# A change to a kernel

A Trainium2 kernel in Tile. Each change is traced through the code before it is run; then its result is given, and at the end why.

## The inputs

The reference program's inputs, by name, type and shape:

~~~text
x: float32 [8, 256, 512]
ctx_2048: float32 [8, 256, 512]
L0_xattn_Wq: float32 [512, 512]
L0_xattn_Wk: float32 [128, 512]
L0_xattn_Wv: float32 [128, 512]
L0_xattn_Wfc: float32 [512, 512]
L0_xattn_bfc: float32 [512]
L0_ffn_gate_w: float32 [32, 512]
L0_ffn_Wg: float32 [32, 512, 192]
L0_ffn_Wu: float32 [32, 512, 192]
L0_ffn_Wd: float32 [32, 192, 512]
L0_ffn_cWg: float32 [16, 512, 128]
L0_ffn_cWu: float32 [16, 512, 128]
L0_ffn_cWd: float32 [16, 128, 512]
~~~

## The kernel

This version passes the check below. Parts that the changes do not touch are left out, as marked.

~~~python
from functools import partial
from contextlib import ExitStack, nullcontext
import concourse.bass as bass
import concourse.tile as tile
from concourse import mybir
from concourse.ap import dram_disjoint_views
from concourse.masks import make_identity
from concourse._compat import with_exitstack
F32 = mybir.dt.float32
I32 = mybir.dt.int32
U32 = mybir.dt.uint32
AF = mybir.ActivationFunctionType
ALU = mybir.AluOpType
AX = mybir.AxisListType
P = 128
B, S, E = 8, 256, 512
HEADS, GROUPS, HD = 32, 8, 16
NT = B * S // P
KC = E // P
NE, NCH, TOPK = 32, 16, 4
SMALL_SCALE = 0.05
LN_EPS = 1e-5
AHEAD, AHEAD_OF = 2, B - 2
CAPS = [352] + [320] * 3 + [304] * 4 + [288] * 4 + [272] * 5 + [256] * 2 + [240] * 6
CAPS += [224] * 3 + [208, 192, 160, 128]
RANKS = [len(CAPS) - 1, len(CAPS) - 2] + list(range(len(CAPS) - 2))
SHARES = [CAPS[r] for r in RANKS]
NS = (max(CAPS) + P - 1) // P
HALF, QUARTER = P // 2, P // 4
WARM = 24
MAXT = B * S
NO_ONE = NS * P
class InOrder:
    def __init__(self, tc, engine):
        self.tc, self.engine, self.last = tc, engine, None
    def __getattr__(self, name):
        instruction = getattr(self.engine, name)
        def issue(*args, **kwargs):
            this = instruction(*args, **kwargs)
            if self.last is not None:
                self.tc.add_manual_dep(
                    this.ins, self.last.ins.name,
                    mybir.DependencyInfo(mybir.DependencyClass.NoSync, mybir.DependencyReason.SCHED_ONLY),
                    reason="its slot comes later",
                )
            self.last = this
            return this
        return issue
@with_exitstack
def xattn_moe(ctx: ExitStack, tc, x, ctxT, wqT, wkT, wvT, wfcT, bfc, gateT, wx, ws, out):
    nc = tc.nc
    pe, dve, act = (InOrder(tc, e) for e in (nc.tensor, nc.vector, nc.scalar))
    const = ctx.enter_context(tc.tile_pool(name="const", bufs=1))
    small = ctx.enter_context(tc.tile_pool(name="small", bufs=4))
    xn_all = nc.dram_tensor("xn_all", (B * S + NO_ONE, E), F32, kind="Internal").ap()
    lists = nc.dram_tensor("lists", (NE * MAXT, 2), F32, kind="Internal").ap()
    tbl_i = nc.dram_tensor("tbl_i", (P, 2), I32, kind="Internal").ap()
    tbl_f = nc.dram_tensor("tbl_f", (P, 1), F32, kind="Internal").ap()
    list_views = dram_disjoint_views(lists, NT * TOPK)
    ident = const.tile([P, P], F32, tag="ident", name="ident")
    make_identity(nc, ident)
    ones = const.tile([P, P], F32, tag="ones", name="ones")
    dve.memset(ones, 1.0)
    taken = const.tile([P, NE], F32, tag="taken", name="taken")
    dve.memset(taken, 0.0)
    block = const.tile([P, 2], F32, tag="block", name="block")
    free = const.tile([P, 2], F32, tag="free", name="free")
# ... lines 68 to 71 left out
    mhalf = const.tile([P, 1], F32, tag="mhalf", name="mhalf")
    nc.gpsimd.memset(mhalf, -0.5)
    gate_sb = const.tile([P, KC, NE], F32, tag="gate", name="gate_sb")
    fills = []
    def counting(name, n, step, per_partition, base=0):
        i = const.tile([P, n], I32, tag=f"{name}_i", name=f"{name}_i")
        nc.gpsimd.iota(i, [[step, n]], base=base, channel_multiplier=per_partition)
        f = const.tile([P, n], F32, tag=f"{name}_f", name=f"{name}_f")
        fills.append(lambda: dve.tensor_copy(f, i))
        return i, f
    token_i = const.tile([P, NT], I32, tag="token", name="token_i")
    nc.gpsimd.iota(token_i, [[P, NT]], base=NO_ONE, channel_multiplier=1)
    _, part_f = counting("part", 1, 0, 1)
    _, col_f = counting("col", P, 1, 0)
    iota_e = col_f[:, :NE]
    _, base_f = counting("base", NE, MAXT, 0)
    _, edge_f = counting("edge", MAXT // P, P, 0)
    earlier = const.tile([P, P], F32, tag="earlier", name="earlier")
    fills.append(lambda: dve.tensor_scalar(earlier, col_f, part_f, None, ALU.is_gt))
    nothing = const.tile([P, E], F32, tag="nothing", name="nothing")
    ys = ctx.enter_context(tc.tile_pool(name="ys", bufs=1))
    ls = ctx.enter_context(tc.tile_pool(name="ls", bufs=6))
    no_one = const.tile([NE, NO_ONE, 2], F32, tag="no_one", name="no_one")
    caps = const.tile([P, NE], F32, tag="caps", name="caps")
    units = [
        [const.tile([P, NS * P], F32, tag=f"{n}{i}", name=f"{n}{i}") for n in "atb"]
        for i in range(2)
    ]
    def fill():
        for f in fills:
            f()
        for i in range(NE):
            if i == 0 or CAPS[i] != CAPS[i - 1]:
                nc.gpsimd.memset(caps[:, i:], float(CAPS[i]))
        for u in units[0] + units[1]:
            nc.gpsimd.memset(u, 0.0)
    def fill_blanks():
        dve.memset(nothing, 0.0)
        dve.memset(no_one, 0.0)
        nc.gpsimd.iota(
            no_one[:, :, 0].bitcast(I32), [[1, NO_ONE]], base=0, channel_multiplier=0
        )
    with ExitStack() as att:
        a6 = att.enter_context(tc.tile_pool(name="a6", bufs=6))
        aq = att.enter_context(tc.tile_pool(name="aq", bufs=3))
        a2 = att.enter_context(tc.tile_pool(name="a2", bufs=2))
        a3 = att.enter_context(tc.tile_pool(name="a3", bufs=3))
        aw = att.enter_context(tc.tile_pool(name="aw", bufs=1))
        bw = att.enter_context(tc.tile_pool(name="bw", bufs=1))
        b3 = att.enter_context(tc.tile_pool(name="b3", bufs=3))
        b2 = att.enter_context(tc.tile_pool(name="b2", bufs=2))
        ax = att.enter_context(tc.tile_pool(name="ax", bufs=8))
        ps_s = att.enter_context(tc.tile_pool(name="ps_s", bufs=1, space=bass.MemoryType.PSUM))
        ps_t = att.enter_context(tc.tile_pool(name="ps_t", bufs=1, space=bass.MemoryType.PSUM))
        ps_m = att.enter_context(tc.tile_pool(name="ps_m", bufs=4, space=bass.MemoryType.PSUM))
        acc = {}
        def statistics(src, n):
            st = small.tile([P, 6], F32, tag="st", name=f"st{n}")
            latest["seen"] = dve.bn_stats(st, src)
            mv = small.tile([P, 2], F32, tag="mv", name=f"mv{n}")
            dve.bn_aggr(mv, st)
            ve = small.tile([P, 1], F32, tag="ve", name=f"ve{n}")
            dve.tensor_scalar(ve, mv[:, 1:2], LN_EPS, None, ALU.add)
            rstd = small.tile([P, 1], F32, tag="rstd", name=f"rstd{n}")
            latest["rstd"] = nc.gpsimd.tensor_tensor(rstd, ve, mhalf, ALU.pow)
            return mv, rstd
        def scaled(dst, src, of):
            mv, rstd = of
            latest["scaled"] = dve.tensor_scalar(
                dst, src, mv[:, 0:1], rstd, ALU.subtract, ALU.mult
            )
        later = []
        def hold(load):
            if passed:
                tc.add_manual_dep(
                    load.ins, passed[-1].ins.name,
                    mybir.DependencyInfo(mybir.DependencyClass.Sync, mybir.DependencyReason.DATA),
                    reason="earlier loads go first",
                )
        passed, latest = [], {}
        def load_x(b):
            for t in (2 * b, 2 * b + 1):
                acc[t] = ax.tile([P, E], F32, tag="acc", name=f"acc{t}")
                hold(nc.sync.dma_start(out=acc[t], in_=x[t * P : (t + 1) * P, :]))
        def load_ctx(b, queue=nc.sync):
            t = b3.tile([P, KC, S], F32, tag="ctx", name=f"ctx_{b}")
            latest["load"] = queue.dma_start(
                out=t, in_=ctxT[b].rearrange("p (kc n) -> p kc n", kc=KC)
            )
            return t
        wq_sb = bw.tile([P, KC, E], F32, tag="wq", name="wq_sb")
        wk_sb = bw.tile([P, KC, P], F32, tag="wk", name="wk_sb")
        wv_sb = bw.tile([P, KC, P], F32, tag="wv", name="wv_sb")
        wfc_sb = aw.tile([P, KC, E], F32, tag="wfc", name="wfc_sb")
        bfc_sb = aw.tile([P, E], F32, tag="bfc", name="bfc_sb")
        for t, queue in ((0, nc.sync), (1, nc.scalar)):
            acc[t] = ax.tile([P, E], F32, tag="acc", name=f"acc{t}")
# ... lines 169 to 172 left out
        with tc.issue_after(latest["load"].ins):
            act.activation(small.tile([P, 1], F32, tag="warm", name="warm"), ones[:, :1], AF.Exp)
        pm = ps_m.tile([P, KC, P], F32, tag="pm", name="pm_warm")
        for i in range(WARM):
            pe.transpose(pm[:, i % KC, :], ident, ident)
        mixers = [aw.tile([P, 2, GROUPS, 32], F32, tag=f"va{i}", name=f"va{i}") for i in range(3)]
        def clear_values():
            clear = nc.gpsimd.memset(mixers[0], 0.0)
            tc.add_manual_dep(
# ... lines 182 to 207 left out
        def norm(t):
            xns[t] = b2.tile([P, E], F32, tag=f"xn{t % 2}", name=f"xn_{t}")
            of = statistics(acc[t], f"a{t}")
            def scale():
                scaled(xns[t], acc[t], of)
                nc.gpsimd.tensor_tensor(acc[t], acc[t], bfc_sb, ALU.add)
            later.append(scale)
        def project(b):
            xT = b2.tile([P, KC, S], F32, tag="xT", name=f"xT_{b}")
            qT = [aq.tile([P, KC, S], F32, tag=f"qT{r}", name=f"qT_{b}_{r}") for r in range(2)]
            kT = a2.tile([P, 2, S], F32, tag="kT", name=f"kT_{b}")
            k1 = b3.tile([P, 2, S], F32, tag="k1", name=f"k1_{b}")
# ... lines 220 to 222 left out
            def turn_x(i):
                t = 2 * b + i
                pm = ps_m.tile([P, KC, P], F32, tag="pm", name=f"pmx_{t}")
                for c in range(KC):
                    pe.transpose(pm[:, c, :], xns[t][:, c * P : (c + 1) * P], ident)
                (dve.tensor_copy if t == 1 else act.copy)(xT[:, :, i * P : (i + 1) * P], pm)
            def keys():
                pm = ps_m.tile([P, S], F32, tag="pm", name=f"pmk_{b}")
# ... lines 231 to 238 left out
                def bare():
                    for r in range(2):
                        act.activation(kT[:, r, :], pm, AF.Copy, scale=block[:, r : r + 1])
                def with_ones():
                    act.activation(
                        k1[:, 0, :], pm, AF.Identity, scale=block[:, 0:1], bias=free[:, 0:1]
                    )
                    dve.tensor_scalar(
                        k1[:, 1, :], pm, block[:, 1:2], free[:, 1:2], ALU.mult, ALU.add
                    )
# ... lines 249 to 253 left out
            def values():
                pm = ps_m.tile([P, 2, P], F32, tag="pm", name=f"pmv_{b}")
                for i in range(2):
                    for kc in range(KC):
                        pe.matmul(
                            pm[:, i, :],
                            lhsT=c_sb[:, kc, i * P : (i + 1) * P],
                            rhs=wv_sb[:, kc, :],
                            start=(kc == 0),
                            stop=(kc == KC - 1),
                        )
                act.copy(v[:, :, :, :HD], pm.rearrange("p i (g d) -> p i g d", d=HD))
            def queries(c):
                pm = ps_m.tile([P, S], F32, tag="pm", name=f"pmq_{b}_{c}")
                for kc in range(KC):
                    pe.matmul(
                        pm,
                        lhsT=wq_sb[:, kc, c * P : (c + 1) * P],
                        rhs=xT[:, kc, :],
                        start=(kc == 0),
                        stop=(kc == KC - 1),
                    )
                for r in range(2):
                    act.activation(qT[r][:, c, :], pm, AF.Copy, scale=1.0 / HD**0.5)
# ... lines 278 to 283 left out
        def scores(k, i):
# ... lines 285 to 287 left out
            if i == 0:
                maxima[k] = a2.tile([P, 2, 2, 2, 4], F32, tag="mx", name=f"mx_{k}")
            home = ps_t if 8 * k + i < LAG and i % 2 else ps_s
            sc = home.tile([P, 2, 2, S], F32, tag="st" if home is ps_t else "sc", name=f"sc_{k}_{i}")
# ... lines 292 to 305 left out
        def shift(k):
# ... lines 307 to 309 left out
            pm = ps_m.tile([16, 2, P], F32, tag="pm", name=f"pmn_{k}")
# ... lines 311 to 314 left out
            mT = a2.tile([16, S], F32, tag="mT", name=f"mT_{k}")
# ... lines 316 to 322 left out
        weights = {}
        def soft(k, i):
# ... lines 325 to 327 left out
            pT = a6.tile([P, 2, 2 * S], F32, tag="pT", name=f"pT_{k}_{i}")
            weights[k, r, kh, hf] = pT
            home = ps_s if 8 * k + i + LAG >= 16 * B and i % 2 else ps_t
            st = home.tile([P, 2, 2 * S], F32, tag="sc" if home is ps_s else "st", name=f"st_{k}_{i}")
# ... lines 332 to 342 left out
        def mix(k, r):
            b, c = divmod(k, 2)
            v = ready[b][3]
            po = ps_m.tile([P, 2 * S], F32, tag="pm", name=f"po_{k}_{r}")
# ... lines 347 to 355 left out
            os = a2.tile([P, 2, S], F32, tag="os", name=f"os_{k}_{r}")
            act.copy(os.rearrange("p j q -> p (j q)"), po)
            mixed[k, r] = os
        def unturn(k, r):
            b, c = divmod(k, 2)
            os = mixed.pop((k, r))
            if (c, r) == (0, 0):
                mixed[b] = a2.tile([P, 2, 2, 2, 2, 4, HD], F32, tag="o", name=f"o_{b}")
            pm = ps_m.tile([P, 2, 2, 4, 32], F32, tag="pm", name=f"pmu_{k}_{r}")
# ... lines 365 to 371 left out
            rr = small.tile([P, 2, 8], F32, tag="rr", name=f"rr_{k}_{r}")
# ... lines 373 to 381 left out
        def finish(t):
            o = mixed[t // 2][:, t % 2].rearrange("p c r j g d -> p (c r j g d)")
            box = {"o": o}
            def turn():
                pm = ps_m.tile([P, KC, P], F32, tag="pm", name=f"pmo_{t}")
                for c in range(KC):
                    pe.transpose(pm[:, c, :], box["o"][:, c * P : (c + 1) * P], ident)
                oT = a2.tile([P, KC, P], F32, tag="oT", name=f"oT_{t}")
                act.copy(oT, pm)
                box["oT"] = oT
            def fc(h):
                half = slice(h * (E // 2), (h + 1) * (E // 2))
                pm = ps_m.tile([P, E // 2], F32, tag="pm", name=f"pmf_{t}_{h}")
# ... lines 395 to 405 left out
                row = box["row"] = a3.tile([P, E], F32, tag="row", name=f"row_{t}")
                def stats():
                    of = statistics(acc[t], f"f{t}")
                    act.dma_start(out=out[NO_ONE + t * P :][:P], in_=acc[t])
                    def scale():
                        scaled(row, acc[t], of)
                        later.append(
                            lambda: act.dma_start(out=xn_all[NO_ONE + t * P :][:P], in_=row)
                        )
                    later.append(scale)
                later.append(stats)
            def turn_h():
                pm = ps_m.tile([P, KC, P], F32, tag="pm", name=f"pmh_{t}")
                for c in range(KC):
                    pe.transpose(pm[:, c, :], box["row"][:, c * P : (c + 1) * P], ident)
                hT = a2.tile([P, KC, P], F32, tag="hT", name=f"hT_{t}")
                act.copy(hT, pm)
                box["hT"] = hT
            def route():
                pm = ps_m.tile([P, NE], F32, tag="pm", name=f"pmr_{t}")
# ... lines 426 to 433 left out
                lg = small.tile([P, NE], F32, tag="lg", name=f"lg_{t}")
                dve.tensor_copy(lg, pm)
                top = small.tile([P, 8], F32, tag="top", name=f"top_{t}")
                dve.max(top, lg)
                which = small.tile([P, 8], U32, tag="which", name=f"which_{t}")
                dve.max_index(which, top, lg)
                nmx = small.tile([P, 1], F32, tag="nmx", name=f"nmx_{t}")
                dve.tensor_scalar(nmx, top[:, 0:1], -1.0, None, ALU.mult)
                ex = small.tile([P, TOPK], F32, tag="ex", name=f"ex_{t}")
                wsum = small.tile([P, 1], F32, tag="wsum", name=f"wsum_{t}")
# ... lines 444 to 448 left out
                e4 = small.tile([P, TOPK], F32, tag="e4", name=f"e4_{t}")
                dve.tensor_copy(e4, which[:, :TOPK])
                hot = small.tile([P, TOPK, NE], F32, tag="hot", name=f"hot_{t}")
# ... lines 452 to 457 left out
                sel = small.tile([P, NE], F32, tag="sel", name=f"sel_{t}")
                dve.tensor_reduce(sel, hot.rearrange("p k e -> p e k"), AX.X, ALU.add)
                box.update(hot=hot, sel=sel, ex=ex, wsum=wsum)
            def place():
                hot, sel, ex = box["hot"], box["sel"], box["ex"]
                pm = ps_m.tile([P, NE], F32, tag="pm", name=f"pmp_{t}")
                pe.matmul(pm, lhsT=ones, rhs=taken, start=True, stop=False)
                pe.matmul(pm, lhsT=earlier, rhs=sel, start=False, stop=True)
                place = small.tile([P, NE], F32, tag="place", name=f"place_{t}")
                dve.tensor_tensor(place, pm, base_f, ALU.add)
                dve.tensor_tensor(taken, taken, sel, ALU.add)
                ent = small.tile([P, TOPK, 2], F32, tag="ent", name=f"ent_{t}")
# ... lines 470 to 472 left out
                rw = small.tile([P, 1], F32, tag="rw", name=f"rw_{t}")
# ... lines 474 to 478 left out
                slot = small.tile([P, TOPK], F32, tag="slot", name=f"slot_{t}")
                dve.tensor_reduce(slot, hot, AX.X, ALU.add)
                slot_i = small.tile([P, TOPK], I32, tag="slot_i", name=f"slot_i_{t}")
# ... lines 482 to 493 left out
        def ranked(name, took=None):
            pm = ps_m.tile([NE, 1], F32, tag="pm", name=f"pm_{name}")
# ... lines 496 to 498 left out
            pr = ps_m.tile([NE, NE], F32, tag="pm", name=f"pm_{name}s")
# ... lines 500 to 502 left out
            count = const.tile([NE, 1], F32, tag=name, name=name)
            dve.tensor_copy(count, pm)
            key = const.tile([NE, 1], F32, tag="key", name=f"key_{name}")
# ... lines 506 to 508 left out
            more = const.tile([NE, NE], F32, tag="more", name=f"more_{name}")
# ... lines 510 to 513 left out
            def rest():
                rank = const.tile([NE, 1], F32, tag="rank", name=f"rank_{name}")
                dve.tensor_reduce(rank, more, AX.X, ALU.add)
                at_rank = const.tile([NE, NE], F32, tag="at_rank", name=f"at_rank_{name}")
                dve.tensor_scalar(at_rank, iota_e[:NE], rank, None, ALU.is_equal)
                return count, rank, at_rank
            return rest
        first_ones = {}
        def count_ahead():
            first_ones["ranks"] = ranked("so_far")
        def rank_ahead():
            count, rank, at_rank = first_ones["ranks"]()
            done = const.tile([NE, 1], F32, tag="done", name="done_ahead")
            dve.tensor_scalar(done, rank, float(AHEAD), None, ALU.is_lt)
            dve.scalar_tensor_tensor(done, count, float(S), done, ALU.min, ALU.mult)
            took = const.tile([NE, NE], F32, tag="took", name="took")
            dve.tensor_scalar(took, ident[:NE, :NE], done, -1.0, ALU.mult, ALU.mult)
            first_ones.update(at_rank=at_rank, done=done, took=took)
        def choose_ahead():
            pm = ps_m.tile([1, NE], F32, tag="pm", name="pm_ahead")
            pe.matmul(pm, lhsT=part_f[:NE], rhs=first_ones["at_rank"], start=True, stop=True)
            order = const.tile([1, AHEAD], I32, tag="order_ahead", name="order_ahead")
            dve.tensor_copy(order, pm[:, :AHEAD])
            first_ones["order"] = order
        def fetch_ahead():
# ... lines 539 to 544 left out
            for n, e in enumerate(experts):
                li = const.tile([P, S // P, 2], F32, tag=f"li_ahead{n}", name=f"li_ahead{n}")
# ... lines 547 to 551 left out
            for n, e in enumerate(experts):
                def load(tile, source, lo, hi):
                    nc.sync.dma_start(
                        out=tile[:, : hi - lo],
                        in_=source[bass.ds(e, 1), :, lo:hi].rearrange("o p n -> (o p) n"),
                    )
                    return tile
                def flat(pool, tag, size, of):
                    return pool.tile([P, size], F32, tag=tag, name=f"{of}_ahead{n}")
# ... lines 561 to 580 left out
                us = [us[:, kc * 2 * P : (kc + 1) * 2 * P] for kc in range(KC)]
                first_ones["weights", n] = up, us, wa, wt, wb
        def gather_ahead():
            for n in range(AHEAD):
                rows = [b2.tile([P, E], F32, tag=f"xn{j}", name=f"ahead{n}_{j}") for j in range(2)]
                for j in range(2):
                    nc.gpsimd.indirect_dma_start(
                        out=rows[j],
                        out_offset=None,
                        in_=xn_all[: NO_ONE + AHEAD_OF * S],
                        in_offset=bass.IndirectOffsetOnAxis(
                            ap=first_ones["li", n][:, j, 0:1].bitcast(I32), axis=0
                        ),
                    )
                first_ones["rows", n] = rows
        def ahead(n):
            a, at, b = units[n]
            up, us, wa, wt, wb = first_ones["weights", n]
            rows, li = first_ones["rows", n], first_ones["li", n]
            half = KC // 2
            xT = [ax.tile([P, half, S], F32, tag="acc", name=f"xT_ahead{n}_0")]
            xT.append(
                nothing.rearrange("p (c n) -> p c n", c=half) if n
                else ax.tile([P, half, S], F32, tag="acc", name=f"xT_ahead{n}_1")
            )
            sums = {}
            steps = {}
            def turn(kc):
                pm = ps_m.tile([P, S], F32, tag="pm", name=f"pmt_ahead{n}_{kc}")
                for j in range(2):
                    pe.transpose(
                        pm[:, j * P : (j + 1) * P], rows[j][:, kc * P : (kc + 1) * P], ident
                    )
                dst = xT[kc // half][:, kc % half, :]
                if n or kc % 2:
                    act.copy(dst, pm)
                else:
                    dve.tensor_copy(dst, pm)
            def sum_of(name):
                if n:
                    return ps_m.tile([P, S], F32, tag="pm", name=f"pm_ahead{n}_{name}")
                if name in ("g", "us"):
                    pool, tag = (ps_s, "sc") if name == "g" else (ps_t, "st")
                    sums["home"] = pool.tile([P, 4, S], F32, tag=tag, name=f"home_{name}")
                return sums["home"][:, {"g": 0, "u": 1, "ug": 2, "gs": 3, "us": 0}[name], :]
            def product(name, cols):
                sums[name] = sum_of(name)
                for kc in range(KC):
                    pe.matmul(
                        sums[name], lhsT=cols[kc], rhs=xT[kc // half][:, kc % half, :],
                        start=(kc == 0), stop=(kc == KC - 1),
                    )
            def gated():
                sg = b3.tile([P, 2, S], F32, tag="k1", name=f"sg_ahead{n}")
                act.activation(sg[:, 0, :], sums["g"], AF.Silu)
                dve.tensor_tensor(a[:, :S], sg[:, 0, :], sums["u"], ALU.mult)
                steps["sg"] = sg
            def gated_tail():
                st = steps["sg"][:HALF, 1, :]
                act.activation(st, sums["ug"][HALF:], AF.Silu)
                for j in range(2):
                    tok = slice(j * P, (j + 1) * P)
                    dve.tensor_tensor(
                        at[j * HALF : (j + 1) * HALF, tok], st[:, tok], sums["ug"][:HALF, tok],
                        ALU.mult,
                    )
            def gated_small():
                ss = steps["sg"][:, 0, :]
                act.activation(ss, sums["gs"], AF.Silu)
                dve.scalar_tensor_tensor(
                    b[:, :S], ss, SMALL_SCALE, sums["us"], ALU.mult, ALU.mult
                )
            def second():
                toks = [slice(j * P, (j + 1) * P) for j in range(2)]
                py = [ps_m.tile([P, E], F32, tag="pm", name=f"py_ahead{n}_{j}") for j in range(2)]
# ... lines 656 to 663 left out
                for j in range(2):
                    y = ys.tile([P, E], F32, tag=f"y{n}{j}", name=f"y_ahead{n}_{j}")
# ... lines 666 to 678 left out
        LAG = 10
# ... lines 680 to 726 left out
        def put_off():
            now = later[:]
            later.clear()
            for step in now:
                step()
# ... lines 732 to 773 left out
        for s in range(16 * B + LAG + 6):
# ... lines 775 to 786 left out
            if s in idle:
                pm = ps_m.tile([P, KC, P], F32, tag="pm", name=f"idle_{s}")
                for c in range(idle[s]):
                    pe.transpose(pm[:, c % KC, :], ident, ident)
            if s == 18:
# ... lines 792 to 799 left out
                hold(nc.sync.dma_start(
                    out=xn_all[:NO_ONE, :].rearrange("(j p) r -> p j r", p=P),
                    in_=nothing.unsqueeze(1).to_broadcast([P, NS, E]),
                ))
# ... lines 804 to 811 left out
        def ending(i, name):
            last[i][name]()
            put_off()
            put_off()
# ... lines 816 to 833 left out
        count, _, at_rank = ranked("count", first_ones["took"])()
        early[0]["gs"]()
        pm = ps_m.tile([1, NE], F32, tag="pm", name="pm_order")
        pe.matmul(pm, lhsT=part_f[:NE], rhs=at_rank, start=True, stop=True)
        pr = ps_m.tile([1, NE], F32, tag="pm", name="pm_begin")
        pe.matmul(pr, lhsT=first_ones["done"], rhs=at_rank, start=True, stop=True)
        order = const.tile([1, NE], I32, tag="order", name="order")
        dve.tensor_copy(order, pm)
        begin_f = const.tile([1, NE], F32, tag="begin_f", name="begin_f")
        dve.tensor_copy(begin_f, pr)
        dve.scalar_tensor_tensor(begin_f, pm, float(MAXT), begin_f, ALU.mult, ALU.add)
        begin = const.tile([1, NE], I32, tag="begin", name="begin")
# ... lines 846 to 860 left out
    wts = ctx.enter_context(tc.tile_pool(name="wts", bufs=4, reuse_waits="tile"))
    m1 = ctx.enter_context(tc.tile_pool(name="m1", bufs=1, reuse_waits="tile"))
    m2 = ctx.enter_context(tc.tile_pool(name="m2", bufs=2, reuse_waits="tile"))
    m3 = ctx.enter_context(tc.tile_pool(name="m3", bufs=3, reuse_waits="tile"))
    m6 = ctx.enter_context(tc.tile_pool(name="m6", bufs=6, reuse_waits="tile"))
    ps_x = ctx.enter_context(tc.tile_pool(name="ps_x", bufs=2, reuse_waits="tile", space=bass.MemoryType.PSUM))
    ps_u = ctx.enter_context(tc.tile_pool(name="ps_u", bufs=3, reuse_waits="tile", space=bass.MemoryType.PSUM))
    ps_y = ctx.enter_context(tc.tile_pool(name="ps_y", bufs=3, reuse_waits="tile", space=bass.MemoryType.PSUM))
    def weights_of(e_r, n, after=None):
        wm = wts.tile([P, 5 * E], F32, tag="wm", name=f"wm_{n}")
        load = nc.sync.dma_start(out=wm, in_=wx[bass.ds(e_r, 1), :, :].rearrange("o p n -> (o p) n"))
        if after is not None:
            tc.add_manual_dep(
                load.ins, after.ins.name,
                mybir.DependencyInfo(mybir.DependencyClass.Sync, mybir.DependencyReason.DATA),
                reason="the rows before go first",
            )
        sm = wts.tile([P, 3 * E], F32, tag="sm", name=f"sm_{n}")
        loads.append(nc.sync.dma_start(out=sm, in_=ws[bass.ds(e_r, 1), :, :].rearrange("o p n -> (o p) n")))
        return wm, sm
    def list_of(entries, n, ns, few=False):
        li = ls.tile([P, NS + 1, 2], F32, tag="li", name=f"li_{n}")
        held["lists", n] = nc.sync.dma_start(
            out=li[:, :ns, :], in_=entries.rearrange("(j p) c -> p j c", p=P)
        )
        if few:
            nc.sync.dma_start(out=li[HALF:, NS, :], in_=entries[(ns - 1) * P :][:HALF])
        return li
    gathers = {}
    def tokens_of(li, n, ns):
        rows = m3.tile([P, NS, E], F32, tag="rows", name=f"rows_{n}")
        for j in range(ns):
            gathers[n] = nc.gpsimd.indirect_dma_start(
                out=rows[:, j, :],
                out_offset=None,
                in_=xn_all,
                in_offset=bass.IndirectOffsetOnAxis(ap=li[:, j, 0:1].bitcast(I32), axis=0),
            )
        return rows
    def tiles_of(w):
        sizes = [min(P, w - i) for i in range(0, w, P)]
        lots = [
            "" if m > HALF or len(sizes) == 1 else "few" if m > QUARTER else "very few"
            for m in sizes
        ]
        full = lots.count("")
        for j in range(full - full % 2):
            lots[j] = "second" if j % 2 else "first"
        return list(zip(sizes, lots))
    def turned(n, rows, ns):
        xT = m2.tile([P, KC, NS * P], F32, tag="xT", name=f"exT_{n}")
        def chunk(kc):
            pt = ps_x.tile([P, NS * P], F32, tag="pt", name=f"ept_{n}_{kc}")
            for j in range(ns):
                tensor.transpose(
                    pt[:, j * P : (j + 1) * P], rows[:, j, kc * P : (kc + 1) * P], ident
                )
            if kc % 2:
                nc.scalar.copy(xT[:, kc, : ns * P], pt[:, : ns * P])
            else:
                nc.vector.tensor_copy(xT[:, kc, : ns * P], pt[:, : ns * P])
        return xT, chunk
    def inner(n, xT, wm, sm, acts, w, between=lambda kc: None):
        a, at, b = acts
        up = wm[:, : 3 * E].rearrange("p (kc n) -> p kc n", kc=KC)
        us = sm[:, : 2 * E].rearrange("p (kc n) -> p kc n", kc=KC)
        def product(cols, name):
            pu = ps_u.tile([P, NS * P], F32, tag="pu", name=f"pu_{n}_{name}")
            for kc in range(KC):
                tensor.matmul(
                    pu[:, :w], lhsT=cols(kc), rhs=xT[:, kc, :w],
                    start=(kc == 0), stop=(kc == KC - 1),
                )
            return pu
        g = product(lambda kc: up[:, kc, 0:P], "g")
        sg = m3.tile([P, NS * P], F32, tag="sg", name=f"sg_{n}")
        nc.scalar.activation(sg[:, :w], g[:, :w], AF.Silu)
        between(0)
        u = product(lambda kc: up[:, kc, P : 2 * P], "u")
        nc.vector.tensor_tensor(a[:, :w], sg[:, :w], u[:, :w], ALU.mult)
        between(1)
        ug = product(lambda kc: up[:, kc, 2 * P : 3 * P], "ug")
        st = m3.tile([HALF, NS * P], F32, tag="st", name=f"st_{n}")
        nc.scalar.activation(st[:, :w], ug[HALF:, :w], AF.Silu)
        for j, (m, lot) in enumerate(tiles_of(w)):
            tok = slice(j * P, j * P + m)
            half = slice(HALF, P) if lot == "second" else slice(0, HALF)
            nc.vector.tensor_tensor(at[half, tok], st[:, tok], ug[:HALF, tok], ALU.mult)
        between(2)
        g = product(lambda kc: us[:, kc, 0:P], "gs")
        sg = m3.tile([P, NS * P], F32, tag="sg", name=f"ss_{n}")
        nc.scalar.activation(sg[:, :w], g[:, :w], AF.Silu)
        between(3)
        u = product(lambda kc: us[:, kc, P : 2 * P], "us")
        nc.vector.scalar_tensor_tensor(
            b[:, :w], sg[:, :w], SMALL_SCALE, u[:, :w], ALU.mult, ALU.mult
        )
    def down(n, acts, wm, sm, li, weight, w):
# ... lines 959 to 961 left out
        py = {}
        tiles = tiles_of(w)
        def evict(j):
            m, lot = tiles[j]
            y = m6.tile([P, E], F32, tag="y", name=f"y_{n}_{j}")
            if lot == "few":
                y2 = m2.tile([HALF, E], F32, tag="y2", name=f"y2_{n}_{j}")
# ... lines 969 to 974 left out
            elif lot == "very few":
                y2 = m2.tile([QUARTER, E], F32, tag="y2", name=f"y2_{n}_{j}")
# ... lines 977 to 995 left out
        for j, (m, lot) in enumerate(tiles):
            tok = slice(j * P, (j + 1) * P)
            py[j] = ps_y.tile([P, E], F32, tag="py", name=f"py_{n}_{j}")
# ... lines 999 to 1032 left out
    def beyond():
        ps = m1.tile([NE, NE], F32, tag="tmp", name="tmp")
        nc.vector.tensor_tensor(ps, at_rank, caps[:NE], ALU.mult)
        has = m1.tile([NE, 4], F32, tag="has", name="has")
# ... lines 1037 to 1041 left out
        over = m1.tile([NE, 1], F32, tag="over", name="over")
        nc.vector.tensor_tensor(over, has[:, 1:2], has[:, 2:3], ALU.subtract)
        steps = MAXT // P
        edge = m1.tile([NE, steps], F32, tag="edge", name="edge")
        nc.vector.tensor_scalar(edge, edge_f[:NE], over, None, ALU.is_lt)
        extra = m1.tile([NE, 1], F32, tag="extra", name="extra")
        nc.vector.tensor_reduce(extra, edge, AX.X, ALU.add)
        pm = ps_x.tile([NE, 1], F32, tag="pt", name="pm_first")
        nc.tensor.matmul(pm, lhsT=earlier[:NE, :NE], rhs=extra, start=True, stop=True)
        nc.vector.tensor_copy(has[:, 3:4], pm)
        ends_at = m1.tile([NE, 1], F32, tag="ends_at", name="ends_at")
        nc.vector.tensor_tensor(ends_at, has[:, 3:4], extra, ALU.add)
        pm = ps_x.tile([P, 1], F32, tag="pt", name="pm_total")
        nc.tensor.matmul(pm, lhsT=ones[:NE], rhs=extra, start=True, stop=True)
        total = m1.tile([P, 1], I32, tag="total", name="total")
        nc.vector.tensor_copy(total, pm)
        whose = m1.tile([NE, P], F32, tag="whose", name="whose")
# ... lines 1059 to 1062 left out
        pm = ps_x.tile([P, 4], F32, tag="pt", name="pm_whose")
        nc.tensor.matmul(pm, lhsT=whose, rhs=has, start=True, stop=True)
        of = m1.tile([P, 4], F32, tag="of", name="of")
        nc.vector.tensor_copy(of, pm)
        lo = m1.tile([P, 2], F32, tag="lo", name="lo")
# ... lines 1068 to 1074 left out
        ended = m1.tile([P, 1], F32, tag="ended", name="ended")
        nc.vector.tensor_tensor(ended, lo[:, 0:1], lo[:, 1:2], ALU.subtract)
        pair_i = m1.tile([P, 2], I32, tag="pair_i", name="pair_i")
# ... lines 1078 to 1084 left out
        line = m1.tile([1, P, 2], I32, tag="line", name="line")
        nc.sync.dma_start(out=line, in_=tbl_i.rearrange("(o n) c -> o n c", o=1))
        return total, line
    ns_of = [(c + P - 1) // P for c in SHARES]
    held = {}
    loads = []
    def numbers(i):
        with tc.issue_after(loads[-1].ins) if i > 2 else nullcontext():
            held["expert", i] = nc.sync.value_load(
                order[0:1, RANKS[i] : RANKS[i] + 1], min_val=0, max_val=NE - 1
            )
            held["row", i] = nc.sync.value_load(
                begin[0:1, RANKS[i] : RANKS[i] + 1], min_val=0, max_val=NE * MAXT - NS * P
            )
    def fetch_list(i):
        if i < NE:
            if i > 2:
                numbers(i)
            held["list", i] = list_of(
                lists[bass.ds(held["row", i], ns_of[i] * P), :], i, ns_of[i],
                tiles_of(SHARES[i])[-1][1] == "few",
            )
    def fetch_weights(i):
        if i < NE:
            held["weights", i] = weights_of(held["expert", i], i, gathers[1] if i == 2 else None)
    def fetch_tokens(i):
        if i < NE:
            held["tokens", i] = tokens_of(held["list", i], i, ns_of[i])
    before = []
    def in_turn(stores):
        for j, s in enumerate(stores):
            for t in stores[:j]:
                tc.declare_no_dep(s.ins, t.ins, reason="different tokens")
            for t in before:
                tc.add_manual_dep(
                    s.ins, t.ins.name,
                    mybir.DependencyInfo(mybir.DependencyClass.Sync, mybir.DependencyReason.DATA),
                    reason="the same tokens",
                )
        before[:] = stores
    def behind(instruction):
        return tc.issue_after(instruction.ins)
# ... lines 1127 to 1142 left out
    fetch_tokens(0)
    with behind(held["lists", 2]):
        fetch_weights(0)
    fetch_weights(1)
    fetch_tokens(1)
    fetch_weights(2)
    fetch_list(3)
    tensor = pe
    now = turned(0, held["tokens", 0], ns_of[0])
    for kc in range(KC):
        now[1](kc)
    with behind(gathers[1]):
        add_ahead(0)
    with behind(before[-1]):
# ... lines 1157 to 1161 left out
    for i in range(NE):
# ... lines 1163 to 1166 left out
        wm, sm = held["weights", i]
        acts = units[i % 2]
        tensor = nc.tensor if i else pe
        if i + 1 < NE:
            then = turned(i + 1, held["tokens", i + 1], ns_of[i + 1])
            inner(i, now[0], wm, sm, acts, SHARES[i], then[1])
        else:
            inner(i, now[0], wm, sm, acts, SHARES[i])
        now = then
        li = held["list", i]
# ... lines 1177 to 1182 left out
    with tc.For_i(0, n_extra, 1) as i:
        at = line.rearrange("o n c -> o (n c)")
        e_r = nc.sync.value_load(at[:, bass.ds(i * 2, 1)], min_val=0, max_val=NE - 1)
        row_r = nc.sync.value_load(
            at[:, bass.ds(i * 2 + 1, 1)], min_val=0, max_val=NE * MAXT - P
        )
        li = list_of(lists[bass.ds(row_r, P), :], "l", 1)
        wm, sm = weights_of(e_r, "l")
        rows = tokens_of(li, "l", 1)
        ed = m1.tile([P, 1], F32, tag="led", name="led")
        nc.sync.dma_start(out=ed, in_=tbl_f[bass.ds(i, 1), :].to_broadcast([P, 1]))
        weight = m1.tile([P, 1], F32, tag="weight", name="weight")
        nc.vector.scalar_tensor_tensor(
            weight, part_f, ed, li[:, 0, 1:2], ALU.is_ge, ALU.mult
        )
        xT, chunk = turned("l", rows, 1)
        for kc in range(KC):
            chunk(kc)
        inner("l", xT, wm, sm, units[0], P)
        last = down("l", units[0], wm, sm, li, lambda j: weight, P)
        for t in before:
            tc.add_manual_dep(
# ... lines 1205 to 1208 left out
def kernel(**inputs):
    import numpy as np
    import concourse.bacc as bacc
    from concourse.bass_utils import run_bass_kernel_spmd
    def turned(a):
        return np.ascontiguousarray(np.asarray(a).T)
    def heads(a, *order):
        a = a.reshape(E, 4, 2, 2, 2, HD)
        return np.ascontiguousarray(a.transpose(order).reshape(E, E))
    def rows_first(a):
        n, _, w = a.shape
        return a.reshape(n, KC, P, w).transpose(0, 2, 1, 3)
    def chunks(a):
        flat = rows_first(a.reshape(-1, E, a.shape[-1]))
        return np.ascontiguousarray(flat.reshape(*a.shape[:-2], P, -1))
    def first_layer(*blocks):
        return rows_first(np.concatenate(blocks, axis=2)).reshape(NE, P, -1)
# ... lines 1226 to 1230 left out
    given = {
# ... lines 1232 to 1242 left out
        "wx": np.ascontiguousarray(
            np.concatenate([large, d[:, :P], np.tile(d[:, P:], (1, 2, 1))], axis=2)
# ... lines 1245 to 1249 left out
    for name, a in given.items():
        arrays[f"in_{name}_dram"] = a
        args.append(
            nc.dram_tensor(
# ... lines 1254 to 1256 left out
    args.append(nc.dram_tensor("out_dram", (B * S + NO_ONE, E), F32, kind="ExternalOutput").ap())
# ... lines 1258 to 1262 left out
~~~

## The check

Each version is built for the chip and then run in the instruction-level simulator with its race detector on. The run must end, and the outputs must be finite and agree with the reference within bounds. A version can fail by a data race, a semaphore race, a deadlock, NaN or inf, wrong values, a read of memory that it has not written, or a refusal by the build. The simulator fills memory that was never written with NaN and refuses most reads of bytes that still belong to an earlier tile. Tile gives a tile its slot at its first write; tiles of one tag take their slots in the order in which the code first writes them, while other ready work may be reordered; a deadlock over slots is found when the kernel is built.

## Change 1, to the kernel above

~~~diff
--- before.py
+++ after.py
@@ -9,6 +9,7 @@
 F32 = mybir.dt.float32
 I32 = mybir.dt.int32
 U32 = mybir.dt.uint32
+U16 = mybir.dt.uint16
 AF = mybir.ActivationFunctionType
 ALU = mybir.AluOpType
 AX = mybir.AxisListType
@@ -30,6 +31,10 @@
 WARM = 24
 MAXT = B * S
 NO_ONE = NS * P
+def halves_of(a):
+    return a.bitcast(U16).rearrange("p (n two) -> p two n", two=2)
+def joined(copy, dst, turned, kc):
+    copy(halves_of(dst), turned.rearrange("p (two c) n -> p c two n", two=2)[:, kc])
 class InOrder:
     def __init__(self, tc, engine):
         self.tc, self.engine, self.last = tc, engine, None
@@ -115,7 +120,7 @@
         a6 = att.enter_context(tc.tile_pool(name="a6", bufs=6))
         aq = att.enter_context(tc.tile_pool(name="aq", bufs=3))
         a2 = att.enter_context(tc.tile_pool(name="a2", bufs=2))
-        a3 = att.enter_context(tc.tile_pool(name="a3", bufs=3))
+        a3 = att.enter_context(tc.tile_pool(name="a3", bufs=2))
         aw = att.enter_context(tc.tile_pool(name="aw", bufs=1))
         bw = att.enter_context(tc.tile_pool(name="bw", bufs=1))
         b3 = att.enter_context(tc.tile_pool(name="b3", bufs=3))
@@ -409,9 +414,14 @@
                     act.dma_start(out=out[NO_ONE + t * P :][:P], in_=acc[t])
                     def scale():
                         scaled(row, acc[t], of)
-                        later.append(
-                            lambda: act.dma_start(out=xn_all[NO_ONE + t * P :][:P], in_=row)
-                        )
+                        def split():
+                            halves = a3.tile([P, E], F32, tag="halves", name=f"halves_{t}", bufs=1)
+                            act.copy(
+                                halves.bitcast(U16).rearrange("p (two n) -> p two n", two=2),
+                                halves_of(row),
+                            )
+                            act.dma_start(out=xn_all[NO_ONE + t * P :][:P], in_=halves)
+                        later.append(split)
                     later.append(scale)
                 later.append(stats)
             def turn_h():
@@ -592,11 +602,17 @@
                             ap=first_ones["li", n][:, j, 0:1].bitcast(I32), axis=0
                         ),
                     )
-                first_ones["rows", n] = rows
+                turned = first_ones["turned", n] = aq.tile(
+                    [P, 2 * KC, S], U16, tag=f"qT{n}", name=f"turned_ahead{n}"
+                )
+                for j in range(2):
+                    nc.sync.dma_start(
+                        out=turned[:, :, j * P : (j + 1) * P], in_=rows[j].bitcast(U16), transpose=True
+                    )
         def ahead(n):
             a, at, b = units[n]
             up, us, wa, wt, wb = first_ones["weights", n]
-            rows, li = first_ones["rows", n], first_ones["li", n]
+            halves, li = first_ones["turned", n], first_ones["li", n]
             half = KC // 2
             xT = [ax.tile([P, half, S], F32, tag="acc", name=f"xT_ahead{n}_0")]
             xT.append(
@@ -606,16 +622,8 @@
             sums = {}
             steps = {}
             def turn(kc):
-                pm = ps_m.tile([P, S], F32, tag="pm", name=f"pmt_ahead{n}_{kc}")
-                for j in range(2):
-                    pe.transpose(
-                        pm[:, j * P : (j + 1) * P], rows[j][:, kc * P : (kc + 1) * P], ident
-                    )
-                dst = xT[kc // half][:, kc % half, :]
-                if n or kc % 2:
-                    act.copy(dst, pm)
-                else:
-                    dve.tensor_copy(dst, pm)
+                copy = act.copy if n or kc % 2 else dve.tensor_copy
+                joined(copy, xT[kc // half][:, kc % half, :], halves, kc)
             def sum_of(name):
                 if n:
                     return ps_m.tile([P, S], F32, tag="pm", name=f"pm_ahead{n}_{name}")
@@ -861,20 +869,15 @@
     wts = ctx.enter_context(tc.tile_pool(name="wts", bufs=4, reuse_waits="tile"))
     m1 = ctx.enter_context(tc.tile_pool(name="m1", bufs=1, reuse_waits="tile"))
     m2 = ctx.enter_context(tc.tile_pool(name="m2", bufs=2, reuse_waits="tile"))
+    mh = ctx.enter_context(tc.tile_pool(name="mh", bufs=2, reuse_waits="tile"))
     m3 = ctx.enter_context(tc.tile_pool(name="m3", bufs=3, reuse_waits="tile"))
     m6 = ctx.enter_context(tc.tile_pool(name="m6", bufs=6, reuse_waits="tile"))
-    ps_x = ctx.enter_context(tc.tile_pool(name="ps_x", bufs=2, reuse_waits="tile", space=bass.MemoryType.PSUM))
+    ps_x = ctx.enter_context(tc.tile_pool(name="ps_x", bufs=1, reuse_waits="tile", space=bass.MemoryType.PSUM))
     ps_u = ctx.enter_context(tc.tile_pool(name="ps_u", bufs=3, reuse_waits="tile", space=bass.MemoryType.PSUM))
-    ps_y = ctx.enter_context(tc.tile_pool(name="ps_y", bufs=3, reuse_waits="tile", space=bass.MemoryType.PSUM))
-    def weights_of(e_r, n, after=None):
+    ps_y = ctx.enter_context(tc.tile_pool(name="ps_y", bufs=4, reuse_waits="tile", space=bass.MemoryType.PSUM))
+    def weights_of(e_r, n):
         wm = wts.tile([P, 5 * E], F32, tag="wm", name=f"wm_{n}")
-        load = nc.sync.dma_start(out=wm, in_=wx[bass.ds(e_r, 1), :, :].rearrange("o p n -> (o p) n"))
-        if after is not None:
-            tc.add_manual_dep(
-                load.ins, after.ins.name,
-                mybir.DependencyInfo(mybir.DependencyClass.Sync, mybir.DependencyReason.DATA),
-                reason="the rows before go first",
-            )
+        nc.sync.dma_start(out=wm, in_=wx[bass.ds(e_r, 1), :, :].rearrange("o p n -> (o p) n"))
         sm = wts.tile([P, 3 * E], F32, tag="sm", name=f"sm_{n}")
         loads.append(nc.sync.dma_start(out=sm, in_=ws[bass.ds(e_r, 1), :, :].rearrange("o p n -> (o p) n")))
         return wm, sm
@@ -887,16 +890,23 @@
             nc.sync.dma_start(out=li[HALF:, NS, :], in_=entries[(ns - 1) * P :][:HALF])
         return li
     gathers = {}
-    def tokens_of(li, n, ns):
-        rows = m3.tile([P, NS, E], F32, tag="rows", name=f"rows_{n}")
-        for j in range(ns):
+    def tokens_of(li, n, w):
+        rows = mh.tile([P, NS, E], F32, tag="rows", name=f"rows_{n}")
+        for j, (m, _) in enumerate(tiles_of(w)):
             gathers[n] = nc.gpsimd.indirect_dma_start(
-                out=rows[:, j, :],
+                out=rows[:m, j, :],
                 out_offset=None,
                 in_=xn_all,
-                in_offset=bass.IndirectOffsetOnAxis(ap=li[:, j, 0:1].bitcast(I32), axis=0),
+                in_offset=bass.IndirectOffsetOnAxis(ap=li[:m, j, 0:1].bitcast(I32), axis=0),
             )
         return rows
+    def turn_halves(rows, n, w):
+        halves = mh.tile([P, 2 * KC, NS * P], U16, tag="halves", name=f"halves_{n}")
+        for j, (m, _) in enumerate(tiles_of(w)):
+            nc.sync.dma_start(
+                out=halves[:, :, j * P : j * P + m], in_=rows[:m, j, :].bitcast(U16), transpose=True
+            )
+        return halves
     def tiles_of(w):
         sizes = [min(P, w - i) for i in range(0, w, P)]
         lots = [
@@ -907,18 +917,11 @@
         for j in range(full - full % 2):
             lots[j] = "second" if j % 2 else "first"
         return list(zip(sizes, lots))
-    def turned(n, rows, ns):
+    def turned(n, halves, w):
         xT = m2.tile([P, KC, NS * P], F32, tag="xT", name=f"exT_{n}")
         def chunk(kc):
-            pt = ps_x.tile([P, NS * P], F32, tag="pt", name=f"ept_{n}_{kc}")
-            for j in range(ns):
-                tensor.transpose(
-                    pt[:, j * P : (j + 1) * P], rows[:, j, kc * P : (kc + 1) * P], ident
-                )
-            if kc % 2:
-                nc.scalar.copy(xT[:, kc, : ns * P], pt[:, : ns * P])
-            else:
-                nc.vector.tensor_copy(xT[:, kc, : ns * P], pt[:, : ns * P])
+            copy = nc.scalar.copy if kc % 2 else nc.vector.tensor_copy
+            joined(copy, xT[:, kc, :w], halves[:, :, :w], kc)
         return xT, chunk
     def inner(n, xT, wm, sm, acts, w, between=lambda kc: None):
         a, at, b = acts
@@ -1106,10 +1109,13 @@
             )
     def fetch_weights(i):
         if i < NE:
-            held["weights", i] = weights_of(held["expert", i], i, gathers[1] if i == 2 else None)
+            held["weights", i] = weights_of(held["expert", i], i)
     def fetch_tokens(i):
         if i < NE:
-            held["tokens", i] = tokens_of(held["list", i], i, ns_of[i])
+            held["tokens", i] = tokens_of(held["list", i], i, SHARES[i])
+    def turn_tokens(i):
+        if i < NE:
+            held["halves", i] = turn_halves(held["tokens", i], i, SHARES[i])
     before = []
     def in_turn(stores):
         for j, s in enumerate(stores):
@@ -1143,12 +1149,14 @@
     fetch_tokens(0)
     with behind(held["lists", 2]):
         fetch_weights(0)
+    turn_tokens(0)
     fetch_weights(1)
     fetch_tokens(1)
+    turn_tokens(1)
     fetch_weights(2)
     fetch_list(3)
     tensor = pe
-    now = turned(0, held["tokens", 0], ns_of[0])
+    now = turned(0, held["halves", 0], SHARES[0])
     for kc in range(KC):
         now[1](kc)
     with behind(gathers[1]):
@@ -1164,11 +1172,12 @@
             fetch_tokens(i + 3)
         fetch_weights(i + 3)
         fetch_list(i + 4)
+        turn_tokens(i + 2)
         wm, sm = held["weights", i]
         acts = units[i % 2]
         tensor = nc.tensor if i else pe
         if i + 1 < NE:
-            then = turned(i + 1, held["tokens", i + 1], ns_of[i + 1])
+            then = turned(i + 1, held["halves", i + 1], SHARES[i + 1])
             inner(i, now[0], wm, sm, acts, SHARES[i], then[1])
         else:
             inner(i, now[0], wm, sm, acts, SHARES[i])
@@ -1188,14 +1197,14 @@
         )
         li = list_of(lists[bass.ds(row_r, P), :], "l", 1)
         wm, sm = weights_of(e_r, "l")
-        rows = tokens_of(li, "l", 1)
+        rows = tokens_of(li, "l", P)
         ed = m1.tile([P, 1], F32, tag="led", name="led")
         nc.sync.dma_start(out=ed, in_=tbl_f[bass.ds(i, 1), :].to_broadcast([P, 1]))
         weight = m1.tile([P, 1], F32, tag="weight", name="weight")
         nc.vector.scalar_tensor_tensor(
             weight, part_f, ed, li[:, 0, 1:2], ALU.is_ge, ALU.mult
         )
-        xT, chunk = turned("l", rows, 1)
+        xT, chunk = turned("l", turn_halves(rows, "l", P), P)
         for kc in range(KC):
             chunk(kc)
         inner("l", xT, wm, sm, units[0], P)
~~~

### Trace

1. The hunks in order.
- `U16`, `halves_of`, `joined`: views of fp32 bytes as 16-bit pairs, and a strided copy that rejoins them.
- `a3`: bufs 3 to 2; a new tag `halves` with bufs=1.
- `finish`: `split` writes `halves` from `row` and stores `halves` to `xn_all`.
- `gather_ahead`: `turned` in `aq` tag `qT{n}`, four transposing DMAs on `nc.sync`.
- `ahead`: `turn` loses its PE transposes and PSUM tile, and uses `joined`.
- Pools: `mh` (2 bufs) added; `ps_x` 2 to 1, `ps_y` 3 to 4.
- `weights_of`: the manual dependency goes.
- `tokens_of`: `mh` rows, partial partitions `:m`; new `turn_halves`; `turned` uses `joined`.
- Call sites: `turn_tokens(0)`, `(1)`, `(i + 2)`, and the loop over extras.

2. Layout of the stored row. `halves_of(row)` is [P, two, 512] with step 2 in the last dim; the destination `p (two n)` places all low halves at 0..511 and all high halves at 512..1023. Each is 1024 U16 per partition, equal to 512 fp32. Both views are [P, 2, 512]. The copy runs on ScalarE from uint16 to uint16. Does the value survive? The Trainium skill says ScalarE computes in fp32 internally; integers 0..65535 are exact in fp32, and a copy rounds back to the same integer. SBUF alone is involved, so the narrow PSUM write rule does not bite.

3. Transposed layout. A row tile `.bitcast(U16)` is [m, 1024], and the destination `turned[:, :, j*P:(j+1)*P]` is [128, 8, 128]. A transposed 1024 column index splits as c*128+p: chunks 0..3 hold low halves of features kc*128+p, chunks 4..7 the high halves. `joined` rearranges `p (two c) n -> p c two n` with two=2 and takes `[:, kc]`, giving chunks kc and 4+kc as low and high. The destination `halves_of(dst)` has low at 2n and high at 2n+1. Shapes: for `ahead`, dst [P, 256] becomes [P, 2, 256], source [P, 2, 256]. For the experts, `:w` on both sides. Values match, provided the DMA places source column c*128+p at [p, c, :]; that is the natural reading of the 3-D output, and the builder's reading is not printed.

4. Legality of the transpose. The Trainium skill's DMA page lists: HWDGE, SBUF destination, 2-byte dtype, partition dim a multiple of 16, 32-byte alignment. Issue is on `nc.sync`. Sizes m: CAPS 352 gives 128, 128, 96; 320 gives 64; 304 gives 48; 288 gives 32; 272 gives 16; 256 gives 128, 128; 240 gives 112; 224 gives 96; 208 gives 80; 192 gives 64; 160 gives 32; 128 is whole. All multiples of 16. Offsets j*P U16 are 256 bytes; a chunk stride is 384*2 = 768 bytes, a multiple of 32. uint16 is a 2-byte dtype, though the page's parenthesis names bf16 and fp16; an X-bar transpose moves bits. The source is SBUF, which the page permits, since only the destination is constrained.

5. Are two transposing streams possible? All transposes come from `nc.sync`; the gathers on gpsimd carry no transpose. Only one stream exists, and Tile serializes streams in any case.

6. Partial rows. Gathers write `rows[:m, j, :]`, the transpose reads `rows[:m, j, :]`, writes columns j*P..j*P+m, and `joined` reads `:w`. With w=272: columns 0..127, 128..255, 256..271, all written. xT columns `:w` are written, and `inner` reads `xT[:, kc, :w]`. What of `down`? It reads `acts` and not xT in the printed signature; its body is partly left out. The unit tiles beyond w were zeroed by `fill` and were not written past w before either.

7. Rows of padding entries. The `no_one` lists point to rows 0..383 of `xn_all`, stored as zeros from `nothing`; splitting zeros gives zeros. The gather ahead takes `xn_all[: NO_ONE + AHEAD_OF * S]`, whose real rows come from `split`. Does every consumer of `xn_all` know the new layout? The two gathers are the printed readers, and both are changed. `turn_h` reads `box["row"]`, still the unsplit row. `out` is stored from `acc`. This holds.

8. One more deferral. Before: stats, scale, store, at three drains of `later`; `split` replaces the store lambda at the same drain. `ending` calls `put_off()` twice after a step, as before, so the final store is appended and issued at the same point as before. No store is dropped by the change.

9. Slots of `a3`. `row` now has 2 slots; `row_t` is read by `turn_h` and `split`. Could row t+2's first write, `scaled`, precede in DVE order something row t's readers wait for? The readers are PE transposes and an ACT copy, both InOrder. `split` of t is issued one drain after `scale` of t; `turn_h` of t is issued in a schedule partly left out. A deadlock needs `scale` of t+2 issued before `turn_h` of t; `finish` proceeds per token tile, and two tiles make a batch, so two rows would cover a batch if batch b's `turn_h` comes before the next batch's rows. The schedule lines are left out, and the count was chosen with the third slot exchanged for `halves`: 3*2 KiB before, 2*2+1*2 KiB after, equal bytes. For `halves` with one slot, the copy of t+1 on ACT waits for the DMA of t, which ACT itself issued earlier; no cycle.

10. Slot of `turned`. `[P, 8, 256]` U16 is 4096 bytes; `qT` is `[P, 4, 256]` F32, 4096 bytes: equal. `aq` has 3 buffers per `qT{r}`. The DMA transpose first writes when the slot of an earlier qT is freed. Would a later qT be put after it and wait on `turned`? `gather_ahead` runs after the first AHEAD_OF=6 batches; qT_7 takes one other slot. Three slots hold qT_6, qT_7 and turned. `turned` is read by ACT and DVE `turn` late; no further qT follows batch 7 apart from it. That closes.

11. PSUM: `ps_x` [P, 384] and `[NE, 1]` take a bank each; 1+3+4 = 8 banks, as 2+3+3. With `ps_x` down to one, `beyond` writes `pm_first`, copied, then `pm_total`, copied, then `pm_whose`, copied: each is evacuated before the next first write. `ps_y` at 4 only loosens.

12. SBUF for the expert phase: rows go from 3 to 2 buffers of 6 KiB, and `halves` adds 2*(8*384*2 = 6144): 24 KiB against 18, growth 6 KiB. The full total is not formed here.

13. Slots of `mh` in the loop. `tokens_of(i+3)` writes rows slot (i+3)%2, held by i+1, whose reader is `turn_tokens(i+1)`, issued at trip i-1. `turn_tokens(i+2)` writes halves slot i%2, whose readers are the chunks of i, run during trip i-1. Rows 2 is fetched in left-out lines; it reuses rows 0, whose transpose is already issued. In the code the transpose of i+2 follows `fetch_weights(i+3)` and `fetch_list(i+4)`: weights slot (i+3)%4 is that of i-1, freed by trip i-1's `down`; no cycle back. `held["tokens", 2]` must exist at trip 0's `turn_tokens(2)`; the guard before `fetch_tokens(i + 3)` and lines 1157 to 1161 are left out, and the old code read tokens 2 at trip 1.

14. The removed dependency only paced a weight load; `wm_2` is written by its own slot with nothing else ordered by it. In the extras loop, `turn_halves` precedes `chunk`, and `tensor` stays `nc.tensor` for `inner`.

15. Weighing: layouts agree, sizes are multiples of 16, every read column is written. Open points are the left-out order of `row` and the SBUF growth of 6 KiB. The riskiest new access is the transposing DMA into `halves[:, :, j*P : j*P+m]`, closed by `for j, (m, _) in enumerate(tiles_of(w))` with every m a multiple of 16. The forecast is a pass, with a build refusal or slot deadlock as the residual risk.

Verdict before the run: it passes the check (chance of passing: 66 in 100).

### Result

The version produced NaN or inf.

~~~text
NonfiniteError: halves_0_1026 has 112 nan elements, 0.1708984375%
~~~

## Trying a fix

The message counts 112 NaN elements, 0.1708984375%, so 65536 in all: the F32 tile [P, E] named `halves_{t}`, with t = 0. `split` packs low 16-bit halves into the first half of each row, so two unrelated low halves make one F32 word. About one in 256 of those 32768 words has an all-ones exponent: 128 expected, 112 counted. The tile's F32 type, set by the change, makes `act.dma_start` likely read these bits as numbers. A repair must carry packed rows as integers from `split` to the transposes. Patching the tile alone would leave `xn_all` and both gathers reading the same words as F32, and mixed types would make a cast, so `xn_all`, both `rows` and the blank rows' view become I32 too.

~~~diff
--- before.py
+++ after.py
@@ -58,5 +58,5 @@
     const = ctx.enter_context(tc.tile_pool(name="const", bufs=1))
     small = ctx.enter_context(tc.tile_pool(name="small", bufs=4))
-    xn_all = nc.dram_tensor("xn_all", (B * S + NO_ONE, E), F32, kind="Internal").ap()
+    xn_all = nc.dram_tensor("xn_all", (B * S + NO_ONE, E), I32, kind="Internal").ap()
     lists = nc.dram_tensor("lists", (NE * MAXT, 2), F32, kind="Internal").ap()
     tbl_i = nc.dram_tensor("tbl_i", (P, 2), I32, kind="Internal").ap()
@@ -416,5 +416,5 @@
                         scaled(row, acc[t], of)
                         def split():
-                            halves = a3.tile([P, E], F32, tag="halves", name=f"halves_{t}", bufs=1)
+                            halves = a3.tile([P, E], I32, tag="halves", name=f"halves_{t}", bufs=1)
                             act.copy(
                                 halves.bitcast(U16).rearrange("p (two n) -> p two n", two=2),
@@ -593,5 +593,5 @@
         def gather_ahead():
             for n in range(AHEAD):
-                rows = [b2.tile([P, E], F32, tag=f"xn{j}", name=f"ahead{n}_{j}") for j in range(2)]
+                rows = [b2.tile([P, E], I32, tag=f"xn{j}", name=f"ahead{n}_{j}") for j in range(2)]
                 for j in range(2):
                     nc.gpsimd.indirect_dma_start(
@@ -808,5 +808,5 @@
                 hold(nc.sync.dma_start(
                     out=xn_all[:NO_ONE, :].rearrange("(j p) r -> p j r", p=P),
-                    in_=nothing.unsqueeze(1).to_broadcast([P, NS, E]),
+                    in_=nothing.bitcast(I32).rearrange("p (o e) -> p o e", o=1).to_broadcast([P, NS, E]),
                 ))
             if s in do_ahead:
@@ -892,5 +892,5 @@
     gathers = {}
     def tokens_of(li, n, w):
-        rows = mh.tile([P, NS, E], F32, tag="rows", name=f"rows_{n}")
+        rows = mh.tile([P, NS, E], I32, tag="rows", name=f"rows_{n}")
         for j, (m, _) in enumerate(tiles_of(w)):
             gathers[n] = nc.gpsimd.indirect_dma_start(
~~~

Every printed transfer of packed words now has I32 on both sides, so no bit pattern counts as NaN and no cast arises; 4-byte elements keep every size and offset. The U16 views are unchanged, and fp32 returns only after `joined` has paired the halves. Left-out lines that use `xn_all` as F32 would break, and the transposing DMAs, which run only later, may hide a layout or ordering fault. A pass is likelier than not. Chance of passing: 77 in 100.

The patched version passed the check.

The run confirms that packed rows carried as I32 meet no refusal; the patched version was not run on a chip. The patch only quiets the check: the same bytes move. It gives up the F32 test on these transfers, where a true NaN would now pass unseen until a later instruction reads the rejoined rows as F32. No hunk was tested alone. The forecast's "Every printed transfer of packed words now has I32 on both sides" is false: the transposes read `bitcast(U16)` into U16. Bitcasting each transfer is another possible repair, untried.

## Why change 1 failed

The deciding rule is the check's "NaN or inf", which reaches a tile on the way and not only the outputs. Before the change the store took `row`, whole normalised floats, so F32 described its bytes. On a chip (not run), the Trainium skill makes a DMA cast only when dtypes differ, a float32r destination apart; F32 to F32 is a copy. By that rule the bytes arrive intact, and the objection comes from the checker.

The trace in hindsight. Step 2 stopped short. It worked out the exact layout, "all low halves at 0..511 and all high halves at 512..1023", and asked only whether each uint16 survives ScalarE. It assumed that a tile holding the right bytes is acceptable under any declared dtype. The printed `F32` in the allocation and `in_=halves` without a bitcast, set beside the check's "NaN or inf", would have raised the question.

Step 7 had a second chance. It asked whether readers of `xn_all` know the new layout, but not what the F32 store and gathers carry; the zero rows are harmless under either type.

Step 6 is too broad where it leaves the unit tiles beyond `w` as `fill` zeroed them: `ahead` writes `a[:, :S]`, 256 columns, where `SHARES[0]` is 128, and an earlier expert with a larger share writes further than a later one in the same unit. The change leaves this as it was, and the failure does not turn on it.

Step 10 ends with "That closes" on a placement of `gather_ahead` that is not printed. Step 15 called the transposing DMA the riskiest new access and forecast a pass; the message points instead at the tile that `split` fills. Its residual risks, a build refusal or slot deadlock, did not occur: the failing version was built and ran as far as the NaN, and the patched version passes with the same slot counts in `a3` and `mh`.

To carry over. When a change carries bits that are not whole floats in a buffer declared F32, read its words as F32 and ask whether one can be NaN or inf, as here where a mantissa tail lands on the exponent bits, because this check can reject NaN on the way even where only bytes are moved.
